# Attention tail reworked: whole-graph context scaling with a transposed reciprocal, a 12-slot turned-probability ring, and a new PSUM bank assignment

A Trainium2 kernel in raw Bass, reviewed for correctness before it was run.

## The reference

~~~python
import numpy as np
import jax
import jax.numpy as jnp
def _softmax(x, axis=-1):
    return jax.nn.softmax(x, axis=axis)
def _gelu(x):
    return jax.nn.gelu(x, approximate=True)
def _silu(x):
    return jax.nn.silu(x)
def _sigmoid(x):
    return jax.nn.sigmoid(x)
def _layernorm(x, axis=-1, eps=1e-05):
    m = jnp.mean(x, axis=axis, keepdims=True)
    v = jnp.var(x, axis=axis, keepdims=True)
    return (x - m) / jnp.sqrt(v + eps)
def _scatter_add(tgt, idx, src, axis=0):
    return tgt.at[idx].add(src)
def _segment_sum(src, seg, n):
    return jax.ops.segment_sum(src, seg, n)
kernel_name = 'mk_adj_resnorm_d1_adj_r2_4fe635'
def setup_inputs(seed: int=0):
    np.random.seed(seed)
    _w = jnp.asarray
    def _rec_inputs():
        import jax
        import jax.numpy as jnp
        _gk = jax.random.key(seed)
        x = 7.22e-05 + 1 * jax.random.normal(jax.random.fold_in(_gk, 1), (32, 256, 256), jnp.float32)
        _a = jax.random.bernoulli(jax.random.fold_in(_gk, 2), 0.0625, (32, 256, 256))
        _a = jnp.logical_or(_a, jnp.swapaxes(_a, -1, -2))
        _a = jnp.logical_or(_a, jnp.eye(256, dtype=bool))
        _af = _a.astype(jnp.float32)
        _af = _af * jax.random.uniform(jax.random.fold_in(_gk, 3), (32, 256, 256), jnp.float32, 0.05, 1)
        adj = _af
        return (x, adj)
    x, adj = _rec_inputs()
    def _L0_gnn_setup():
        import jax, jax.numpy as jnp
        import numpy as np
        EMBED_DIM = 256
        NUM_HEADS = 8
        HEAD_DIM = EMBED_DIM // NUM_HEADS
        SCALE = HEAD_DIM ** (-0.5)
        B, S = (16, 512)
        key = jax.random.key(seed)
        ks = jax.random.split(key, 12)
        init = lambda k, shape: jax.random.normal(k, shape, dtype=jnp.float32) * EMBED_DIM ** (-0.5)
        return {'x': jax.random.normal(ks[0], (B, S, EMBED_DIM), dtype=jnp.float32), 'adj_matrix': jax.random.uniform(ks[1], (B, S, S), dtype=jnp.float32), 'bond_matrix': jax.random.uniform(ks[2], (B, S, S), dtype=jnp.float32), 'Wq': init(ks[3], (EMBED_DIM, EMBED_DIM)), 'bq': jnp.zeros((EMBED_DIM,), jnp.float32), 'Wk': init(ks[4], (EMBED_DIM, EMBED_DIM)), 'bk': jnp.zeros((EMBED_DIM,), jnp.float32), 'Wv': init(ks[5], (EMBED_DIM, EMBED_DIM)), 'bv': jnp.zeros((EMBED_DIM,), jnp.float32), 'Wo': init(ks[6], (EMBED_DIM, EMBED_DIM)), 'bo': jnp.zeros((EMBED_DIM,), jnp.float32), 'seq_len': S}
    _L0_gnn_all = _L0_gnn_setup()
    _L0_gnn_in = {k: v for k, v in _L0_gnn_all.items() if k in ('Wq', 'bq', 'Wk', 'bk', 'Wv', 'bv', 'Wo', 'bo')}
    del _L0_gnn_all
    return {'x': x, 'adj': adj, 'L0_gnn_Wq': _L0_gnn_in['Wq'], 'L0_gnn_bq': _L0_gnn_in['bq'], 'L0_gnn_Wk': _L0_gnn_in['Wk'], 'L0_gnn_bk': _L0_gnn_in['bk'], 'L0_gnn_Wv': _L0_gnn_in['Wv'], 'L0_gnn_bv': _L0_gnn_in['bv'], 'L0_gnn_Wo': _L0_gnn_in['Wo'], 'L0_gnn_bo': _L0_gnn_in['bo']}
def reference(x, adj, L0_gnn_Wq, L0_gnn_bq, L0_gnn_Wk, L0_gnn_bk, L0_gnn_Wv, L0_gnn_bv, L0_gnn_Wo, L0_gnn_bo):
    import jax
    import jax.numpy as jnp
    def _L0_gnn_ref(x, adj_matrix, bond_matrix, Wq, bq, Wk, bk, Wv, bv, Wo, bo, seq_len):
        import jax, jax.numpy as jnp
        import numpy as np
        EMBED_DIM = 256
        NUM_HEADS = 8
        HEAD_DIM = EMBED_DIM // NUM_HEADS
        SCALE = HEAD_DIM ** (-0.5)
        B, S = (16, 512)
        b = x.shape[0]
        def proj(W, bias):
            y = jnp.einsum('bse,fe->bsf', x, W) + bias
            return y.reshape(b, seq_len, NUM_HEADS, HEAD_DIM).transpose(0, 2, 1, 3)
        q, k, v = (proj(Wq, bq), proj(Wk, bk), proj(Wv, bv))
        scores = jnp.einsum('bhqd,bhkd->bhqk', q, k) * SCALE
        mask = (adj_matrix + bond_matrix)[:, None, :, :]
        scores = scores * mask
        attn = jax.nn.softmax(scores, axis=-1)
        ctx = jnp.einsum('bhqk,bhkd->bhqd', attn, v)
        ctx = ctx.transpose(0, 2, 1, 3).reshape(b, seq_len, EMBED_DIM)
        return jnp.einsum('bse,fe->bsf', ctx, Wo) + bo
    x = _layernorm(x + _L0_gnn_ref(x, adj, adj, L0_gnn_Wq, L0_gnn_bq, L0_gnn_Wk, L0_gnn_bk, L0_gnn_Wv, L0_gnn_bv, L0_gnn_Wo, L0_gnn_bo, 256), axis=-1)
    return x
_drawn_inputs = setup_inputs
def setup_inputs(seed=0):
    import zlib
    import numpy as np
    out = dict(_drawn_inputs(seed))
    spreads = {'L0_gnn_bq': (0.0, 0.457),
     'L0_gnn_bk': (0.0, 0.57),
     'L0_gnn_bv': (0.0, 0.1),
     'L0_gnn_bo': (0.0, 0.1)}
    factors = {}
    for name, (base, spread) in spreads.items():
        noise = np.random.default_rng([zlib.crc32(name.encode()), seed]).standard_normal(out[name].shape)
        drawn = base * np.exp(spread * noise) if base else spread * noise
        out[name] = jnp.asarray(drawn.astype(out[name].dtype))
    for name, factor in factors.items():
        out[name] = (out[name] * factor).astype(out[name].dtype)
    return out
~~~

## The kernel before

This version passed the check below.

~~~python
from contextlib import ExitStack
import concourse.bass as bass
from concourse import mybir
from concourse.alu_op_type import AluOpType as ALU
ACT = mybir.ActivationFunctionType
AXIS = mybir.AxisListType
F32 = mybir.dt.float32
F32R = mybir.dt.float32r
P = 128
B, S, E = 32, 256, 256
H, D = 8, 32
T = S // P
J = P // D
PAIRS = B // 2
EPS = 1e-5
LOWEST = -3.4028234e38
FACTOR = 2.0 * float(D) ** -0.5
RING = 4
KQ_SLOTS = {(0, 7): (0, 0), (1, 0): (0, 1), (1, 3): (1, 0), (1, 4): (1, 1),
            (1, 7): (2, 0), (0, 0): (2, 1), (0, 3): (3, 0), (0, 4): (3, 1)}
KQ_CUT_SLOTS = {(1, 1): 0, (1, 5): 1, (0, 1): 2, (0, 5): 3}
X_SLOTS = {(0, 4): 0, (0, 5): 1}
ON_ACT = (4,)
TERMS = [(a, b, t) for a, b in ((0, 0), (0, 1), (1, 0)) for t in range(T)]
def build(nc, x, x_t, adj, adj_t, wq, wk, wv, wo, bq, bk, bv, bo, out):
    ctx = ExitStack()
    with ctx:
        def sb(name, shape, dt=F32):
            return ctx.enter_context(nc.sbuf_tensor(name, shape, dt))
        def bank(name):
            return ctx.enter_context(nc.psum_tensor(name, [P, 512], F32))
        def sem(name):
            return ctx.enter_context(nc.semaphore(name))
        xt = sb("xt", [P, T, 2 * S])
        xt_parts = sb("xt_parts", [P, 2, 2, T, 2 * S], F32R)
        xr = sb("xr", [P, 2, 2, T, E])
        adj_rows = sb("adj_rows", [P, 2, 2, T, S])
        w_parts = sb("w_parts", [P, 2, 4, T, E], F32R)
        b_q, b_k, b_v = (sb(f"b_{n}", [P, T]) for n in "qkv")
        b_o = sb("b_o", [1, E])
        bias = sb("bias", [P, E])
        whole = sb("whole", [P, 2, 512])
        parts = sb("parts", [P, 4, T * 512], F32R)
        stack = sb("stack", [P, 2, 2, J, T * 512], F32R)
        v = sb("v", [P, 2, 2, T, E])
        top = sb("top", [P, 2, H, T])
        low_top = sb("low_top", [P, 2, H, T])
        sums = sb("sums", [P, 2, H, T])
        shares = sb("shares", [P, 2, H, T])
        probs = sb("probs", [P, RING, T * S])
        turned_probs = sb("turned_probs", [P, H, T * S])
        inverse = sb("inverse", [P, S])
        context = sb("context", [P, 2, S])
        ctx_parts = sb("ctx_parts", [P, 2, 2, 2, S], F32R)
        y = sb("y", [P, 2, T, E])
        stats = sb("stats", [P, T, 6])
        mean_var = sb("mean_var", [P, T, 2])
        scale = sb("scale", [P, 4, T])
        result = sb("result", [P, 2, T, E])
        ident = sb("ident", [P, P])
        ones = sb("ones", [1, P])
        w_whole = turned_probs[:, 4:8, :].rearrange("p w (t e) -> p w t e", t=T)
        row_bank = [bank(f"row_bank{n}") for n in range(2)]
        turn_bank = [bank(f"turn_bank{n}") for n in range(2)]
        ctx_bank = bank("ctx_bank")
        proj_bank = bank("proj_bank")
        out_bank = bank("out_bank")
        v_bank = bank("v_bank")
        weight_in = [sem(f"weight_in_{n}") for n in "kqvo"]
        biases_in = sem("biases_in")
        x_in, adj_in, stored = (
            [sem(f"{name}{n}") for n in range(2)] for name in ("x_in", "adj_in", "stored"))
        xt_in, xt_high, xt_low = sem("xt_in"), sem("xt_high"), sem("xt_low")
        w_high, w_cut = sem("w_high"), sem("w_cut")
        stacked = [[[sem(f"stacked{n}_{w}_{j}") for j in range(J)] for w in "kq"] for n in range(2)]
        cleared, ident_cleared, ident_ready = sem("cleared"), sem("ident_cleared"), sem("ident_ready")
        bias_made, bias_ready = sem("bias_made"), sem("bias_ready")
        kq_made, kq_out, kq_high, kq_low = sem("kq_made"), sem("kq_out"), sem("kq_high"), sem("kq_low")
        v_made, v_ready = sem("v_made"), sem("v_ready")
        rows_made, rows_used, top_ready = sem("rows_made"), sem("rows_used"), sem("top_ready")
        probs_ready, turned = sem("probs_ready"), sem("turned")
        moved_dve, moved_act = sem("moved_dve"), sem("moved_act")
        shares_ready = sem("shares_ready")
        ctx_made, inverted, ctx_ready = sem("ctx_made"), sem("inverted"), sem("ctx_ready")
        ctx_high, ctx_low = sem("ctx_high"), sem("ctx_low")
        out_made, y_ready, stats_ready, mean_ready = (
            sem("out_made"), sem("y_ready"), sem("stats_ready"), sem("mean_ready"))
        var_added, sd_inverted, scale_ready = sem("var_added"), sem("sd_inverted"), sem("scale_ready")
        x_ready, result_ready = sem("x_ready"), sem("result_ready")
        def flat(tile):
            return tile.rearrange("p a b c -> p (a b c)")
        out_d = out.rearrange("b (t p) e -> b p t e", p=P)
        def wait(eng, what, value):
            if value > 0:
                eng.wait_ge(what, value)
        def head(pair, which, o, b):
            j, t = o // T, o % T
            return stack[:, pair % 2, which, j, t * 512 + b * S:t * 512 + (b + 1) * S]
        def kq_bank(pair, c):
            return (*row_bank, *turn_bank)[c] if pair == 0 else proj_bank
        def wait_moved(eng, g, o):
            if o < 0:
                g, o = g - 1, o + H
            if o in ON_ACT:
                wait(eng, moved_act, len(ON_ACT) * g + ON_ACT.index(o) + 1)
            else:
                wait(eng, moved_dve, (H - len(ON_ACT)) * g + o + 1 - sum(n < o for n in ON_ACT))
        def stack_first(eng, copy, which, j):
            eng.wait_ge(kq_low, 2 * which + 2)
            for group in range(J):
                part = group % 2 if which == 0 else group // 2
                copy(stack[D * group:D * (group + 1), 0, which, j, :],
                     parts[D * j:D * (j + 1), 2 * which + part, :]).then_inc(stacked[0][which][j], 16)
        def run_steps(step):
            for g in range(-4, B + 3):
                step(g)
        def is_graph(g):
            return 0 <= g < B
        def is_pair(g):
            return 0 <= g // 2 < PAIRS
        def kq_ahead(g, o, slots):
            if g % 2:
                return 3
            return 4 if (0, o) in slots and slots is KQ_SLOTS and o == 7 else 2
        block = ctx.enter_context(nc.Block())
        @block.sync
        def _(sp):
            sp.dma_start(xt[:].rearrange("p t s -> p (t s)"), x_t[0]).then_inc(xt_in, 16)
            for n, dram in enumerate((wk, wq, wv, wo)):
                sp.dma_start(w_whole[:, n], dram).then_inc(weight_in[n], 16)
                if n == 0:
                    for tile, bias_dram in ((b_k, bk), (b_q, bq)):
                        sp.dma_start(tile[:], bias_dram).then_inc(biases_in, 16)
            for tile, dram in ((b_v, bv), (b_o, bo)):
                sp.dma_start(tile[:], dram).then_inc(biases_in, 16)
            def step(g):
                if g % 2 == 0 or not is_pair(g + 3):
                    return
                pair = (g + 3) // 2
                if g + 5 < 2 * PAIRS:
                    wait(sp, xt_low, 2 * pair + 2)
                    sp.dma_start(xt[:].rearrange("p t s -> p (t s)"), x_t[pair + 1]).then_inc(xt_in, 16)
                for which in range(1 if g == -3 else 2):
                    wait(sp, kq_low, 4 * pair + 2 * which + 2)
                    for j in range(J - 1 if g == -3 else J):
                        wait(sp, rows_made, 8 * g + 2 * j + 2)
                        for group in range(J):
                            part = group % 2 if which == 0 else group // 2
                            sp.dma_start(stack[D * group:D * (group + 1), pair % 2, which, j, :].bitcast(F32),
                                         parts[D * j:D * (j + 1), 2 * which + part, :].bitcast(F32)
                                         ).then_inc(stacked[pair % 2][which][j], 16)
            run_steps(step)
        @block.tensor
        def _(pe):
            def rows(n, o):
                if o % T == 0:
                    for which in range(2):
                        pe.wait_ge(stacked[(n // 2) % 2][which][o // T],
                                   (n // 4) * (J * 16) + J * 16)
                wait(pe, rows_used, 8 * n + o - 1)
                if n == 0 and o == 0:
                    pe.wait_ge(kq_out, 4)
                q, key = head(n // 2, 1, o, n % 2), head(n // 2, 0, o, n % 2)
                for t in range(T):
                    last = nc.tensor.matmul(row_bank[o % 2][:, t * S:(t + 1) * S], q[:, t * P:(t + 1) * P], key,
                                            start=(t == 0), stop=True, skip_group_check=True)
                last.then_inc(rows_made, 1)
            def turn_probs(g, o):
                pe.wait_ge(probs_ready, 8 * g + o + 1)
                if g == 0 and o == 0:
                    pe.wait_ge(ident_ready, 1)
                wait_moved(pe, g, o - 2)
                for t in range(T):
                    for c in range(T):
                        last = nc.tensor.transpose(turn_bank[o % 2][:, c * S + t * P:c * S + (t + 1) * P],
                                                   probs[:, o % RING, t * S + c * P:t * S + (c + 1) * P], ident[:])
                last.then_inc(turned, 1)
            def project_kq(pair, c, half_):
                if c == 0:
                    pe.wait_ge((xt_high, xt_low)[half_], 2 * pair + 2)
                if half_ == 0:
                    if pair == 0:
                        if c in (0, 2):
                            pe.wait_ge(w_cut, c // 2 + 1)
                    else:
                        pe.wait_ge(kq_out, 4 * pair + c)
                features = slice((c % 2) * P, (c % 2 + 1) * P)
                terms = len(TERMS) // 2
                for n, (b, a, t) in enumerate(TERMS[half_ * terms:(half_ + 1) * terms]):
                    last = nc.tensor.matmul(kq_bank(pair, c)[:], w_parts[:, a, c // 2, t, features],
                                            xt_parts[:, pair % 2, b, t, :], start=(half_ == 0 and n == 0),
                                            stop=(half_ == 1 and n == terms - 1), skip_group_check=True)
                if half_ == 1:
                    last.then_inc(kq_made, 1)
            def project_v(n):
                if n == 0:
                    pe.wait_ge(w_cut, 3)
                wait(pe, v_ready, n)
                for tile in range(T):
                    nodes = slice((n % 2) * S + tile * P, (n % 2) * S + (tile + 1) * P)
                    for i, (a, c, t) in enumerate(TERMS):
                        last = nc.tensor.matmul(v_bank[:, tile * E:(tile + 1) * E],
                                                xt_parts[:, (n // 2) % 2, a, t, nodes],
                                                w_parts[:, c, 2, t, :], start=(tile == 0 and i == 0),
                                                stop=(i == len(TERMS) - 1), skip_group_check=True)
                last.then_inc(v_made, 1)
            def turn_shares(g, half_):
                pe.wait_ge(shares_ready, 2 * g + half_ + 1)
                wait(pe, ctx_ready, 2 * g + half_)
                for t in range(T):
                    for o in range(J * half_, J * half_ + J):
                        c = D * (o % J)
                        nc.tensor.matmul(ctx_bank[c:c + D, S + t * P:S + (t + 1) * P],
                                         shares[:, g % 2, o, t:t + 1].to_broadcast([P, D]), ident[:], start=True, stop=True,
                                         tile_position=(0, c), skip_group_check=True)
            def weigh_v(g, half_):
                if half_ == 0:
                    pe.wait_ge(v_ready, g + 1)
                for o in (J * half_ + J - 1, *(n for n in ON_ACT if n // J == half_)):
                    wait_moved(pe, g, o)
                for t in range(T):
                    for o in range(J * half_, J * half_ + J):
                        c = D * (o % J)
                        last = nc.tensor.matmul(ctx_bank[c:c + D, 0:S], v[:, (g // 2) % 2, g % 2, t, o * D:(o + 1) * D],
                                                turned_probs[:, o, t * S:(t + 1) * S], start=(t == 0), stop=(t == T - 1),
                                                tile_position=(0, c), skip_group_check=True)
                last.then_inc(ctx_made, 1)
            def project_out(g):
                pe.wait_ge(ctx_low, 2 * g + 2)
                wait(pe, y_ready, g)
                for n in range(T):
                    nodes = slice(n * P, (n + 1) * P)
                    for i, (a, b, f) in enumerate(TERMS):
                        last = nc.tensor.matmul(out_bank[:, n * E:(n + 1) * E], ctx_parts[:, g % 2, a, f, nodes],
                                                w_parts[:, b, 3, f, :], start=(n == 0 and i == 0),
                                                stop=(i == len(TERMS) - 1), skip_group_check=True)
                last.then_inc(out_made, 1)
            def make_bias():
                pe.wait_ge(cleared, 1)
                pe.wait_ge(biases_in, 4 * 16)
                pe.wait_ge(weight_in[3], 16)
                nc.tensor.matmul(out_bank[:, 0:E], ones[0:1, :], b_o[:], start=True, stop=False)
                for f in range(T):
                    last = nc.tensor.matmul(out_bank[:, 0:E], b_v[:, f:f + 1].to_broadcast([P, P]),
                                            w_whole[:, 3, f, :], start=False, stop=(f == T - 1))
                last.then_inc(bias_made, 1)
            def step(g):
                if g == -2:
                    make_bias()
                for o in range(H):
                    if is_graph(g):
                        turn_probs(g, o)
                    if o < 5 and is_graph(g):
                        rows(g, o + 3)
                    if o >= 5 and is_graph(g + 1):
                        rows(g + 1, o - 5)
                    if (g % 2, o) in KQ_SLOTS:
                        ahead = kq_ahead(g, o, KQ_SLOTS)
                        if is_pair(g + ahead):
                            project_kq((g + ahead) // 2, *KQ_SLOTS[g % 2, o])
                    if o == 1 and is_graph(g - 1):
                        turn_shares(g - 1, 1)
                        weigh_v(g - 1, 1)
                    if o == 2 and is_graph(g + 1):
                        project_v(g + 1)
                    if o == 5 and is_graph(g):
                        turn_shares(g, 0)
                        weigh_v(g, 0)
                    if o == 6 and is_graph(g - 1):
                        project_out(g - 1)
            run_steps(step)
        @block.vector
        def _(dve):
            def reduce_rows(n, o):
                if o == 0:
                    dve.wait_ge(adj_in[(n // 2) % 2], (n // 4) * 16 + 16)
                wait(dve, turned, 8 * n + o - RING + 1)
                dve.wait_ge(rows_made, 8 * n + o + 1)
                for t in range(T):
                    last = nc.vector.tensor_tensor_reduce(
                        probs[:, o % RING, t * S:(t + 1) * S], row_bank[o % 2][:, t * S:(t + 1) * S],
                        adj_rows[:, (n // 2) % 2, n % 2, t, :], FACTOR, LOWEST, ALU.mult, ALU.max,
                        top[:, n % 2, o, t:t + 1])
                last.then_inc(rows_used, 1)
            def lower_top(n, o):
                dve.wait_ge(rows_used, 8 * n + o + 1)
                nc.vector.tensor_reduce(low_top[:, n % 2, o, :], top[:, n % 2, o, :].unsqueeze(2), AXIS.X, ALU.max,
                                        negate=True).then_inc(top_ready, 1)
            def move_turned(g, o):
                dve.wait_ge(turned, 8 * g + o + 1)
                wait(dve, ctx_made, 2 * g - 1 + o // J)
                nc.vector.tensor_copy(turned_probs[:, o, :], turn_bank[o % 2][:]).then_inc(moved_dve, 1)
            def divide(g, half_):
                dve.wait_ge(probs_ready, 8 * g + J * half_ + J)
                heads = slice(J * half_, J * half_ + J)
                nc.vector.reciprocal(shares[:, g % 2, heads, :], sums[:, g % 2, heads, :]).then_inc(shares_ready, 1)
            def scale_context(g, half_):
                dve.wait_ge(inverted, 2 * g + half_ + 1)
                wait(dve, ctx_low, 2 * g + half_ - 1)
                nc.vector.tensor_tensor(context[:, half_, :], ctx_bank[:, 0:S], inverse[:],
                                        ALU.mult).then_inc(ctx_ready, 1)
            def add_residual(g):
                dve.wait_ge(out_made, g + 1)
                dve.wait_ge(x_ready, g + 1)
                wait(dve, result_ready, g - 1)
                nc.vector.tensor_tensor(y[:, g % 2].rearrange("p t e -> p (t e)"), out_bank[:],
                                        xr[:, (g // 2) % 2, g % 2].rearrange("p t e -> p (t e)"),
                                        ALU.add).then_inc(y_ready, 1)
            def row_stats(g, t):
                dve.wait_ge(y_ready, g + 1)
                nc.vector.bn_stats(stats[:, t, :], y[:, g % 2, t, :]).then_inc(stats_ready, 1)
            def aggregate(g):
                dve.wait_ge(stats_ready, T * (g + 1))
                wait(dve, scale_ready, g)
                for t in range(T):
                    last = nc.vector.bn_aggr(mean_var[:, t, :], stats[:, t, :])
                last.then_inc(mean_ready, 1)
            nc.vector.memset(scale[:, 1, :], -0.5)
            nc.vector.memset(ones[:], 1.0).then_inc(cleared, 1)
            for n in range(4):
                high = w_parts[:, 0, n].rearrange("p t e -> p (t e)")
                tile = w_whole[:, n].rearrange("p t e -> p (t e)")
                dve.wait_ge(weight_in[n], 16)
                nc.vector.tensor_copy(high, tile).then_inc(w_high, 1)
                dve.wait_ge(w_high, n + 1)
                nc.vector.tensor_tensor(w_parts[:, 1, n].rearrange("p t e -> p (t e)"), tile, high.bitcast(F32),
                                        ALU.subtract).then_inc(w_cut, 1)
            dve.wait_ge(bias_made, 1)
            nc.vector.tensor_copy(bias[:], out_bank[:, 0:E]).then_inc(bias_ready, 1)
            for which, j in ((0, 3), (1, 0), (1, 2)):
                stack_first(dve, nc.vector.tensor_copy, which, j)
            def step(g):
                for o in range(H):
                    if o < 6 and is_graph(g):
                        reduce_rows(g, o + 2)
                    if o >= 6 and is_graph(g + 1):
                        reduce_rows(g + 1, o - 6)
                    if is_graph(g) and o not in ON_ACT:
                        move_turned(g, o)
                    if o < 6 and is_graph(g):
                        lower_top(g, o + 2)
                    if o >= 6 and is_graph(g + 1):
                        lower_top(g + 1, o - 6)
                    if o == 0 and is_graph(g - 1):
                        divide(g - 1, 1)
                    if o in (0, 1) and is_graph(g - 2):
                        row_stats(g - 2, o)
                    if o == 2 and is_graph(g - 2):
                        aggregate(g - 2)
                    if o == 3 and is_graph(g - 1):
                        scale_context(g - 1, 1)
                    if o == 4 and is_graph(g):
                        divide(g, 0)
                    if o == 6 and is_graph(g):
                        scale_context(g, 0)
                    if o == 7 and is_graph(g - 1):
                        add_residual(g - 1)
            run_steps(step)
        @block.scalar
        def _(act):
            def load_masks(pair):
                wait(act, rows_used, 16 * (pair - 1))
                act.dma_start(flat(adj_rows[:, pair % 2]), adj[pair]).then_inc(adj_in[pair % 2], 16)
            def load_x(pair):
                wait(act, y_ready, 2 * (pair - 1))
                act.dma_start(flat(xr[:, pair % 2]), x[pair]).then_inc(x_in[pair % 2], 16)
            def exp(n, o):
                act.wait_ge(top_ready, 8 * n + o + 1)
                for t in range(T):
                    tile = probs[:, o % RING, t * S:(t + 1) * S]
                    last = nc.scalar.activation(tile, tile, ACT.Exp, bias=low_top[:, n % 2, o, t:t + 1],
                                                accum_out=sums[:, n % 2, o, t:t + 1])
                last.then_inc(probs_ready, 1)
            def move_turned(g, o):
                act.wait_ge(turned, 8 * g + o + 1)
                wait(act, ctx_made, 2 * g - 1 + o // J)
                if g == 0:
                    act.wait_ge(bias_ready, 1)
                nc.scalar.copy(turned_probs[:, o, :], turn_bank[o % 2][:]).then_inc(moved_act, 1)
            def copy_inverse(g, half_):
                act.wait_ge(ctx_made, 2 * g + half_ + 1)
                wait(act, ctx_ready, 2 * g + half_)
                nc.scalar.copy(inverse[:], ctx_bank[:, S:2 * S]).then_inc(inverted, 1)
            def cut_x(pair, t):
                if t == 0:
                    act.wait_ge(xt_in, 16 * pair + 16)
                    wait(act, v_made, 2 * pair - 2)
                nc.scalar.copy(xt_parts[:, pair % 2, 0, t, :], xt[:, t, :]).then_inc(xt_high, 1)
            def read_kq(pair, c):
                act.wait_ge(kq_made, 4 * pair + c + 1)
                wait(act, kq_low, 4 * pair + c - 1)
                if pair == 0 and c == 0:
                    act.wait_ge(biases_in, 4 * 16)
                b = (b_k if c < 2 else b_q)[:, c % 2:c % 2 + 1]
                nc.scalar.activation(whole[:, c % 2, :], kq_bank(pair, c)[:], ACT.Identity, bias=b).then_inc(kq_out, 1)
            def copy_v(n):
                act.wait_ge(v_made, n + 1)
                nc.scalar.copy(v[:, (n // 2) % 2, n % 2].rearrange("p t e -> p (t e)"),
                               v_bank[:]).then_inc(v_ready, 1)
            def store(g):
                act.wait_ge(result_ready, g + 1)
                act.dma_start(out_d[g], result[:, g % 2]).then_inc(stored[g % 2], 16)
            for n in range(2):
                act.sem_inc(stored[n], 16)
            nc.scalar.preload_act_table_set("natural_log_exp_and_others")
            def step(g):
                for o in range(H):
                    if g == -2 and o == 6:
                        stack_first(act, nc.scalar.copy, 1, 1)
                        stack_first(act, nc.scalar.copy, 1, 3)
                    if o < 7 and is_graph(g):
                        exp(g, o + 1)
                    if o == 7 and is_graph(g + 1):
                        exp(g + 1, 0)
                    if is_graph(g) and o in ON_ACT:
                        move_turned(g, o)
                    if o == 1 and g % 2 == 0 and is_pair(g + 2):
                        load_masks((g + 2) // 2)
                    if o == 2 and g % 2 == 0 and is_pair(g):
                        load_x(g // 2)
                    if (g % 2, o) in KQ_CUT_SLOTS:
                        ahead = kq_ahead(g, o, KQ_CUT_SLOTS)
                        if is_pair(g + ahead):
                            read_kq((g + ahead) // 2, KQ_CUT_SLOTS[g % 2, o])
                    if o == 2 and is_graph(g - 1):
                        copy_inverse(g - 1, 1)
                    if o == 3 and is_graph(g + 1):
                        copy_v(g + 1)
                    if (g % 2, o) in X_SLOTS and is_pair(g + 4):
                        cut_x((g + 4) // 2, X_SLOTS[g % 2, o])
                    if o == 6 and is_graph(g):
                        copy_inverse(g, 0)
                    if o == 7 and is_graph(g - 2):
                        store(g - 2)
            run_steps(step)
            for n in range(2):
                act.wait_ge(stored[n], 16 * (B // 2) + 16)
        @block.gpsimd
        def _(pool):
            def cut_kq(pair, c):
                cut = slice((c % 2) * 512, (c % 2 + 1) * 512)
                pool.wait_ge(kq_out, 4 * pair + c + 1)
                if c % 2 == 0:
                    if pair > 0:
                        for j in range(J):
                            pool.wait_ge(stacked[(pair - 1) % 2][c // 2][j], ((pair - 1) // 2 + 1) * (J * 16))
                nc.gpsimd.tensor_copy(parts[:, 2 * (c // 2), cut], whole[:, c % 2, :]).then_inc(kq_high, 1)
                pool.wait_ge(kq_high, 4 * pair + c + 1)
                nc.gpsimd.tensor_tensor(parts[:, 2 * (c // 2) + 1, cut], whole[:, c % 2, :],
                                        parts[:, 2 * (c // 2), cut].bitcast(F32),
                                        ALU.subtract).then_inc(kq_low, 1)
            def low_x(pair, t):
                pool.wait_ge(xt_high, 2 * pair + t + 1)
                nc.gpsimd.tensor_tensor(xt_parts[:, pair % 2, 1, t, :], xt[:, t, :], xt_parts[:, pair % 2, 0, t, :].bitcast(F32),
                                        ALU.subtract).then_inc(xt_low, 1)
            def cut_context(g, half_):
                pool.wait_ge(ctx_ready, 2 * g + half_ + 1)
                wait(pool, out_made, g - 1)
                nc.gpsimd.tensor_copy(ctx_parts[:, g % 2, 0, half_, :], context[:, half_, :]).then_inc(ctx_high, 1)
                pool.wait_ge(ctx_high, 2 * g + half_ + 1)
                nc.gpsimd.tensor_tensor(ctx_parts[:, g % 2, 1, half_, :], context[:, half_, :],
                                        ctx_parts[:, g % 2, 0, half_, :].bitcast(F32), ALU.subtract).then_inc(ctx_low, 1)
            def add_bias(pair, b):
                if b == 0:
                    if pair == 0:
                        pool.wait_ge(bias_ready, 1)
                    pool.wait_ge(x_in[pair % 2], (pair // 2) * 16 + 16)
                tile = xr[:, pair % 2, b]
                nc.gpsimd.tensor_tensor(tile, tile, bias[:].unsqueeze(1).to_broadcast([P, T, E]),
                                        ALU.add).then_inc(x_ready, 1)
            def make_scale(g):
                pool.wait_ge(mean_ready, g + 1)
                wait(pool, result_ready, g)
                nc.gpsimd.tensor_scalar(scale[:, 0, :], mean_var[:, :, 1], EPS, 1.0, ALU.add,
                                        ALU.mult).then_inc(var_added, 1)
                pool.wait_ge(var_added, g + 1)
                nc.gpsimd.tensor_tensor(scale[:, 2, :], scale[:, 0, :], scale[:, 1, :],
                                        ALU.pow).then_inc(sd_inverted, 1)
                pool.wait_ge(sd_inverted, 2 * g + 1)
                nc.gpsimd.tensor_tensor(scale[:, 3, :], mean_var[:, :, 0], scale[:, 2, :],
                                        ALU.mult).then_inc(sd_inverted, 1)
                pool.wait_ge(sd_inverted, 2 * g + 2)
                nc.gpsimd.tensor_scalar(scale[:, 3, :], scale[:, 3, :], -1.0, 0.0, ALU.mult,
                                        ALU.add).then_inc(scale_ready, 1)
            def normalise(g):
                pool.wait_ge(scale_ready, g + 1)
                pool.wait_ge(stored[g % 2], g // 2 * 16 + 16)
                for t in range(T):
                    last = nc.gpsimd.tensor_scalar(result[:, g % 2, t, :], y[:, g % 2, t, :], scale[:, 2, t:t + 1],
                                                   scale[:, 3, t:t + 1], ALU.mult, ALU.add)
                last.then_inc(result_ready, 1)
            nc.gpsimd.memset(ident[:], 0.0).then_inc(ident_cleared, 1)
            pool.wait_ge(ident_cleared, 1)
            nc.gpsimd.affine_select(out=ident[:], in_=ident[:], compare_op=ALU.not_equal, fill=1.0, base=0,
                                    pattern=[[-1, P]], channel_multiplier=1).then_inc(ident_ready, 1)
            pool.wait_ge(cleared, 1)
            def step(g):
                for o in range(H):
                    if (g % 2, o) in KQ_CUT_SLOTS:
                        ahead = kq_ahead(g, o, KQ_CUT_SLOTS)
                        if is_pair(g + ahead):
                            cut_kq((g + ahead) // 2, KQ_CUT_SLOTS[g % 2, o])
                    if o == 3 and is_graph(g - 1):
                        cut_context(g - 1, 1)
                    if o == 3 and is_graph(g - 2):
                        make_scale(g - 2)
                    if (g % 2, o) in X_SLOTS and is_pair(g + 4):
                        low_x((g + 4) // 2, X_SLOTS[g % 2, o])
                    if o == 4 and is_graph(g - 2):
                        normalise(g - 2)
                    if o == 6 and is_graph(g):
                        add_bias(g // 2, g % 2)
                    if o == 7 and is_graph(g):
                        cut_context(g, 0)
            run_steps(step)
def kernel(x, adj, L0_gnn_Wq, L0_gnn_bq, L0_gnn_Wk, L0_gnn_bk, L0_gnn_Wv, L0_gnn_bv, L0_gnn_Wo, L0_gnn_bo):
    import numpy as np
    import concourse.bacc as bacc
    from concourse.bass_utils import run_bass_kernel_spmd
    def rows_in(w):
        return np.ascontiguousarray(w.transpose().reshape(T, P, -1).transpose(1, 0, 2))
    def by_tile(w):
        return w.reshape(J, T, D, -1).transpose(1, 0, 2, 3).reshape(w.shape)
    def pairs(a, order):
        a = a.reshape(PAIRS, 2, T, P, -1).transpose((0, 3, 1, 2, 4) if order == "b t" else (0, 3, 2, 1, 4))
        return np.ascontiguousarray(a.reshape(PAIRS, P, -1))
    x, adj = np.asarray(x), np.asarray(adj)
    wq, wk, wv, wo = (np.asarray(w) for w in (L0_gnn_Wq, L0_gnn_Wk, L0_gnn_Wv, L0_gnn_Wo))
    bq, bk, bv, bo = (np.asarray(b) for b in (L0_gnn_bq, L0_gnn_bk, L0_gnn_bv, L0_gnn_bo))
    data = {
        "x": pairs(x, "b t"),
        "x_t": pairs(x.transpose(0, 2, 1), "t b"),
        "adj": pairs(adj, "b t"),
        "adj_t": pairs(adj.transpose(0, 2, 1), "b t"),
        "wq": rows_in(by_tile(wq)),
        "wk": rows_in(by_tile(wk)),
        "wv": rows_in(wv),
        "wo": rows_in(wo),
        "bq": np.ascontiguousarray(by_tile(bq).reshape(T, P).transpose()),
        "bk": np.ascontiguousarray(by_tile(bk).reshape(T, P).transpose()),
        "bv": np.ascontiguousarray(bv.reshape(T, P).transpose()),
        "bo": bo.reshape(1, E),
    }
    nc = bacc.Bacc("TRN2", target_bir_lowering=False, num_devices=1)
    args = [nc.dram_tensor(f"in_{n}", a.shape, F32, kind="ExternalInput").ap() for n, a in data.items()]
    out = nc.dram_tensor("out", (B, S, E), F32, kind="ExternalOutput").ap()
    build(nc, *args, out)
    r = run_bass_kernel_spmd(nc, [{f"in_{n}": a for n, a in data.items()}], core_ids=[0])
    return r.results[0]["out"]
~~~

## The change

The change handles each graph's context once instead of in two four-head halves. Both halves of the weighted values fill one PSUM bank. The softmax reciprocals are widened on GpSimd and turned by four PE transposes into a bank of their own, so one scale, one copy and one cut serve all eight heads. Turned probabilities move to a ring of twelve slots so that the next graph can start before the previous one is consumed. The value projection shares the output projection's bank to free the bank that the reciprocals need.

~~~diff
--- before.py
+++ after.py
@@ -15,8 +15,9 @@
 EPS = 1e-5
 LOWEST = -3.4028234e38
 FACTOR = 2.0 * float(D) ** -0.5
 RING = 4
+TURNED = 12
 KQ_SLOTS = {(0, 7): (0, 0), (1, 0): (0, 1), (1, 3): (1, 0), (1, 4): (1, 1),
             (1, 7): (2, 0), (0, 0): (2, 1), (0, 3): (3, 0), (0, 4): (3, 1)}
 KQ_CUT_SLOTS = {(1, 1): 0, (1, 5): 1, (0, 1): 2, (0, 5): 3}
 X_SLOTS = {(0, 4): 0, (0, 5): 1}
@@ -47,26 +48,28 @@
         low_top = sb("low_top", [P, 2, H, T])
         sums = sb("sums", [P, 2, H, T])
         shares = sb("shares", [P, 2, H, T])
         probs = sb("probs", [P, RING, T * S])
-        turned_probs = sb("turned_probs", [P, H, T * S])
-        inverse = sb("inverse", [P, S])
-        context = sb("context", [P, 2, S])
+        turned_probs = sb("turned_probs", [P, TURNED, T * S])
+        wide = sb("wide", [P, T, H, D])
+        inverse = sb("inverse", [P, 2 * S])
+        context = sb("context", [P, 2 * S])
         ctx_parts = sb("ctx_parts", [P, 2, 2, 2, S], F32R)
         y = sb("y", [P, 2, T, E])
         stats = sb("stats", [P, T, 6])
         mean_var = sb("mean_var", [P, T, 2])
         scale = sb("scale", [P, 4, T])
         result = sb("result", [P, 2, T, E])
         ident = sb("ident", [P, P])
         ones = sb("ones", [1, P])
-        w_whole = turned_probs[:, 4:8, :].rearrange("p w (t e) -> p w t e", t=T)
+        w_whole = turned_probs[:, 8:12, :].rearrange("p w (t e) -> p w t e", t=T)
         row_bank = [bank(f"row_bank{n}") for n in range(2)]
         turn_bank = [bank(f"turn_bank{n}") for n in range(2)]
         ctx_bank = bank("ctx_bank")
+        inv_bank = bank("inv_bank")
         proj_bank = bank("proj_bank")
         out_bank = bank("out_bank")
-        v_bank = bank("v_bank")
+        v_bank = out_bank
         weight_in = [sem(f"weight_in_{n}") for n in "kqvo"]
         biases_in = sem("biases_in")
         x_in, adj_in, stored = (
             [sem(f"{name}{n}") for n in range(2)] for name in ("x_in", "adj_in", "stored"))
@@ -79,9 +82,9 @@
         v_made, v_ready = sem("v_made"), sem("v_ready")
         rows_made, rows_used, top_ready = sem("rows_made"), sem("rows_used"), sem("top_ready")
         probs_ready, turned = sem("probs_ready"), sem("turned")
         moved_dve, moved_act = sem("moved_dve"), sem("moved_act")
-        shares_ready = sem("shares_ready")
+        shares_ready, widened, inv_made = sem("shares_ready"), sem("widened"), sem("inv_made")
         ctx_made, inverted, ctx_ready = sem("ctx_made"), sem("inverted"), sem("ctx_ready")
         ctx_high, ctx_low = sem("ctx_high"), sem("ctx_low")
         out_made, y_ready, stats_ready, mean_ready = (
             sem("out_made"), sem("y_ready"), sem("stats_ready"), sem("mean_ready"))
@@ -194,8 +197,9 @@
                     last.then_inc(kq_made, 1)
             def project_v(n):
                 if n == 0:
                     pe.wait_ge(w_cut, 3)
+                wait(pe, y_ready, n - 2)
                 wait(pe, v_ready, n)
                 for tile in range(T):
                     nodes = slice((n % 2) * S + tile * P, (n % 2) * S + (tile + 1) * P)
                     for i, (a, c, t) in enumerate(TERMS):
@@ -203,32 +207,34 @@
                                                 xt_parts[:, (n // 2) % 2, a, t, nodes],
                                                 w_parts[:, c, 2, t, :], start=(tile == 0 and i == 0),
                                                 stop=(i == len(TERMS) - 1), skip_group_check=True)
                 last.then_inc(v_made, 1)
-            def turn_shares(g, half_):
-                pe.wait_ge(shares_ready, 2 * g + half_ + 1)
-                wait(pe, ctx_ready, 2 * g + half_)
-                for t in range(T):
-                    for o in range(J * half_, J * half_ + J):
-                        c = D * (o % J)
-                        nc.tensor.matmul(ctx_bank[c:c + D, S + t * P:S + (t + 1) * P],
-                                         shares[:, g % 2, o, t:t + 1].to_broadcast([P, D]), ident[:], start=True, stop=True,
-                                         tile_position=(0, c), skip_group_check=True)
-            def weigh_v(g, half_):
-                if half_ == 0:
-                    pe.wait_ge(v_ready, g + 1)
-                for o in (J * half_ + J - 1, *(n for n in ON_ACT if n // J == half_)):
+            def turn_shares(g):
+                pe.wait_ge(widened, g + 1)
+                wait(pe, inverted, g)
+                for half_ in range(2):
+                    for t in range(T):
+                        last = nc.tensor.transpose(inv_bank[:, half_ * S + t * P:half_ * S + (t + 1) * P],
+                                                   wide[:, t].rearrange("p h d -> p (h d)")[:, half_ * P:(half_ + 1) * P],
+                                                   ident[:])
+                last.then_inc(inv_made, 1)
+            def weigh_v(g):
+                pe.wait_ge(v_ready, g + 1)
+                wait(pe, ctx_ready, g)
+                for o in (H - 1, *ON_ACT):
                     wait_moved(pe, g, o)
-                for t in range(T):
-                    for o in range(J * half_, J * half_ + J):
-                        c = D * (o % J)
-                        last = nc.tensor.matmul(ctx_bank[c:c + D, 0:S], v[:, (g // 2) % 2, g % 2, t, o * D:(o + 1) * D],
-                                                turned_probs[:, o, t * S:(t + 1) * S], start=(t == 0), stop=(t == T - 1),
-                                                tile_position=(0, c), skip_group_check=True)
+                for half_ in range(2):
+                    for t in range(T):
+                        for o in range(J * half_, J * half_ + J):
+                            c = D * (o % J)
+                            last = nc.tensor.matmul(ctx_bank[c:c + D, half_ * S:(half_ + 1) * S],
+                                                    v[:, (g // 2) % 2, g % 2, t, o * D:(o + 1) * D],
+                                                    turned_probs[:, (H * g + o) % TURNED, t * S:(t + 1) * S], start=(t == 0),
+                                                    stop=(t == T - 1), tile_position=(0, c), skip_group_check=True)
                 last.then_inc(ctx_made, 1)
             def project_out(g):
-                pe.wait_ge(ctx_low, 2 * g + 2)
-                wait(pe, y_ready, g)
+                pe.wait_ge(ctx_low, g + 1)
+                pe.wait_ge(v_ready, min(g + 3, B))
                 for n in range(T):
                     nodes = slice(n * P, (n + 1) * P)
                     for i, (a, b, f) in enumerate(TERMS):
                         last = nc.tensor.matmul(out_bank[:, n * E:(n + 1) * E], ctx_parts[:, g % 2, a, f, nodes],
@@ -258,15 +264,12 @@
                         ahead = kq_ahead(g, o, KQ_SLOTS)
                         if is_pair(g + ahead):
                             project_kq((g + ahead) // 2, *KQ_SLOTS[g % 2, o])
                     if o == 1 and is_graph(g - 1):
-                        turn_shares(g - 1, 1)
-                        weigh_v(g - 1, 1)
+                        turn_shares(g - 1)
+                        weigh_v(g - 1)
                     if o == 2 and is_graph(g + 1):
                         project_v(g + 1)
-                    if o == 5 and is_graph(g):
-                        turn_shares(g, 0)
-                        weigh_v(g, 0)
                     if o == 6 and is_graph(g - 1):
                         project_out(g - 1)
             run_steps(step)
         @block.vector
@@ -287,19 +290,19 @@
                 nc.vector.tensor_reduce(low_top[:, n % 2, o, :], top[:, n % 2, o, :].unsqueeze(2), AXIS.X, ALU.max,
                                         negate=True).then_inc(top_ready, 1)
             def move_turned(g, o):
                 dve.wait_ge(turned, 8 * g + o + 1)
-                wait(dve, ctx_made, 2 * g - 1 + o // J)
-                nc.vector.tensor_copy(turned_probs[:, o, :], turn_bank[o % 2][:]).then_inc(moved_dve, 1)
-            def divide(g, half_):
-                dve.wait_ge(probs_ready, 8 * g + J * half_ + J)
-                heads = slice(J * half_, J * half_ + J)
-                nc.vector.reciprocal(shares[:, g % 2, heads, :], sums[:, g % 2, heads, :]).then_inc(shares_ready, 1)
-            def scale_context(g, half_):
-                dve.wait_ge(inverted, 2 * g + half_ + 1)
-                wait(dve, ctx_low, 2 * g + half_ - 1)
-                nc.vector.tensor_tensor(context[:, half_, :], ctx_bank[:, 0:S], inverse[:],
-                                        ALU.mult).then_inc(ctx_ready, 1)
+                wait(dve, ctx_made, (H * g + o - TURNED) // H + 1)
+                nc.vector.tensor_copy(turned_probs[:, (H * g + o) % TURNED, :], turn_bank[o % 2][:]).then_inc(moved_dve, 1)
+            def divide(g):
+                dve.wait_ge(probs_ready, H * g + H)
+                wait(dve, widened, g - 1)
+                nc.vector.reciprocal(shares[:, g % 2], sums[:, g % 2]).then_inc(shares_ready, 1)
+            def scale_context(g):
+                dve.wait_ge(ctx_made, g + 1)
+                dve.wait_ge(inverted, g + 1)
+                wait(dve, ctx_low, g)
+                nc.vector.tensor_tensor(context[:], ctx_bank[:], inverse[:], ALU.mult).then_inc(ctx_ready, 1)
             def add_residual(g):
                 dve.wait_ge(out_made, g + 1)
                 dve.wait_ge(x_ready, g + 1)
                 wait(dve, result_ready, g - 1)
@@ -341,19 +344,15 @@
                         lower_top(g, o + 2)
                     if o >= 6 and is_graph(g + 1):
                         lower_top(g + 1, o - 6)
                     if o == 0 and is_graph(g - 1):
-                        divide(g - 1, 1)
+                        divide(g - 1)
                     if o in (0, 1) and is_graph(g - 2):
                         row_stats(g - 2, o)
                     if o == 2 and is_graph(g - 2):
                         aggregate(g - 2)
                     if o == 3 and is_graph(g - 1):
-                        scale_context(g - 1, 1)
-                    if o == 4 and is_graph(g):
-                        divide(g, 0)
-                    if o == 6 and is_graph(g):
-                        scale_context(g, 0)
+                        scale_context(g - 1)
                     if o == 7 and is_graph(g - 1):
                         add_residual(g - 1)
             run_steps(step)
         @block.scalar
@@ -372,16 +371,14 @@
                                                 accum_out=sums[:, n % 2, o, t:t + 1])
                 last.then_inc(probs_ready, 1)
             def move_turned(g, o):
                 act.wait_ge(turned, 8 * g + o + 1)
-                wait(act, ctx_made, 2 * g - 1 + o // J)
-                if g == 0:
-                    act.wait_ge(bias_ready, 1)
-                nc.scalar.copy(turned_probs[:, o, :], turn_bank[o % 2][:]).then_inc(moved_act, 1)
-            def copy_inverse(g, half_):
-                act.wait_ge(ctx_made, 2 * g + half_ + 1)
-                wait(act, ctx_ready, 2 * g + half_)
-                nc.scalar.copy(inverse[:], ctx_bank[:, S:2 * S]).then_inc(inverted, 1)
+                wait(act, ctx_made, (H * g + o - TURNED) // H + 1)
+                nc.scalar.copy(turned_probs[:, (H * g + o) % TURNED, :], turn_bank[o % 2][:]).then_inc(moved_act, 1)
+            def copy_inverse(g):
+                act.wait_ge(inv_made, g + 1)
+                wait(act, ctx_ready, g)
+                nc.scalar.copy(inverse[:], inv_bank[:]).then_inc(inverted, 1)
             def cut_x(pair, t):
                 if t == 0:
                     act.wait_ge(xt_in, 16 * pair + 16)
                     wait(act, v_made, 2 * pair - 2)
@@ -422,15 +419,13 @@
                         ahead = kq_ahead(g, o, KQ_CUT_SLOTS)
                         if is_pair(g + ahead):
                             read_kq((g + ahead) // 2, KQ_CUT_SLOTS[g % 2, o])
                     if o == 2 and is_graph(g - 1):
-                        copy_inverse(g - 1, 1)
+                        copy_inverse(g - 1)
                     if o == 3 and is_graph(g + 1):
                         copy_v(g + 1)
                     if (g % 2, o) in X_SLOTS and is_pair(g + 4):
                         cut_x((g + 4) // 2, X_SLOTS[g % 2, o])
-                    if o == 6 and is_graph(g):
-                        copy_inverse(g, 0)
                     if o == 7 and is_graph(g - 2):
                         store(g - 2)
             run_steps(step)
             for n in range(2):
@@ -452,15 +447,20 @@
             def low_x(pair, t):
                 pool.wait_ge(xt_high, 2 * pair + t + 1)
                 nc.gpsimd.tensor_tensor(xt_parts[:, pair % 2, 1, t, :], xt[:, t, :], xt_parts[:, pair % 2, 0, t, :].bitcast(F32),
                                         ALU.subtract).then_inc(xt_low, 1)
-            def cut_context(g, half_):
-                pool.wait_ge(ctx_ready, 2 * g + half_ + 1)
+            def spread_shares(g):
+                pool.wait_ge(shares_ready, g + 1)
+                wait(pool, inv_made, g)
+                nc.gpsimd.tensor_copy(wide[:].rearrange("p t h d -> p h t d"),
+                                      shares[:, g % 2].unsqueeze(3).to_broadcast([P, H, T, D])).then_inc(widened, 1)
+            def cut_context(g):
+                high, low = (ctx_parts[:, g % 2, n].rearrange("p f s -> p (f s)") for n in range(2))
+                pool.wait_ge(ctx_ready, g + 1)
                 wait(pool, out_made, g - 1)
-                nc.gpsimd.tensor_copy(ctx_parts[:, g % 2, 0, half_, :], context[:, half_, :]).then_inc(ctx_high, 1)
-                pool.wait_ge(ctx_high, 2 * g + half_ + 1)
-                nc.gpsimd.tensor_tensor(ctx_parts[:, g % 2, 1, half_, :], context[:, half_, :],
-                                        ctx_parts[:, g % 2, 0, half_, :].bitcast(F32), ALU.subtract).then_inc(ctx_low, 1)
+                nc.gpsimd.tensor_copy(high, context[:]).then_inc(ctx_high, 1)
+                pool.wait_ge(ctx_high, g + 1)
+                nc.gpsimd.tensor_tensor(low, context[:], high.bitcast(F32), ALU.subtract).then_inc(ctx_low, 1)
             def add_bias(pair, b):
                 if b == 0:
                     if pair == 0:
                         pool.wait_ge(bias_ready, 1)
@@ -495,24 +495,24 @@
                                     pattern=[[-1, P]], channel_multiplier=1).then_inc(ident_ready, 1)
             pool.wait_ge(cleared, 1)
             def step(g):
                 for o in range(H):
+                    if o == 0 and is_graph(g - 1):
+                        spread_shares(g - 1)
                     if (g % 2, o) in KQ_CUT_SLOTS:
                         ahead = kq_ahead(g, o, KQ_CUT_SLOTS)
                         if is_pair(g + ahead):
                             cut_kq((g + ahead) // 2, KQ_CUT_SLOTS[g % 2, o])
                     if o == 3 and is_graph(g - 1):
-                        cut_context(g - 1, 1)
+                        cut_context(g - 1)
                     if o == 3 and is_graph(g - 2):
                         make_scale(g - 2)
                     if (g % 2, o) in X_SLOTS and is_pair(g + 4):
                         low_x((g + 4) // 2, X_SLOTS[g % 2, o])
                     if o == 4 and is_graph(g - 2):
                         normalise(g - 2)
                     if o == 6 and is_graph(g):
                         add_bias(g // 2, g % 2)
-                    if o == 7 and is_graph(g):
-                        cut_context(g, 0)
             run_steps(step)
 def kernel(x, adj, L0_gnn_Wq, L0_gnn_bq, L0_gnn_Wk, L0_gnn_bk, L0_gnn_Wv, L0_gnn_bv, L0_gnn_Wo, L0_gnn_bo):
     import numpy as np
     import concourse.bacc as bacc
~~~

## The check

The check is the build for the chip, then a run in the instruction-level simulator with its race detector on. The run must end, and the outputs must be finite and agree with the reference within bounds. The ways it can end:

A. it passes
B. a data race: two accesses to the same memory (SBUF, PSUM or DRAM) that nothing orders, a PSUM bank conflict among them
C. a semaphore race: a wait that different increments can meet, or an increment or clear that is not ordered with a wait and can change what the wait sees
D. deadlock or hang: instructions wait on each other for ever, whether the build finds the cycle, the simulator stops, or the run times out
E. NaN or inf turns up in an output or on the way
F. wrong values: finite, but they differ from the reference by more than the check allows
G. a read of memory that was never written or still holds another tile's data, or an access out of bounds
H. the build refuses the kernel: no space, an operand or instruction that the hardware rules do not allow, or a check of the builder such as low-precision accumulation
I. the chip stops the program with an error

## The review, before the run

**Capacity.** PSUM holds 2 row + 2 turn + ctx + inv + proj + out = 8 banks. SBUF comes to about 206.5 KB per partition, under the roughly 208 KiB (212,992 bytes) that is usable. The change adds only two semaphores.

**`turned_probs` ring.** Index k = 8g+o reuses the slot of k-12, which belongs to graph (k-12)//8. The wait `(H * g + o - TURNED) // H + 1` gives 0 or less for k<12, 1 at k=12 and 2 at k=20. `ctx_made` now rises once per graph, so the counts match. `weigh_v(g-1)` runs at PE step g, o=1, before the o>=4 moves that need it, so there is no cycle.

**`w_whole` in slots 8–11.** These are first overwritten by DVE at g=1, o=0..3. DVE's own weight reads come earlier in its stream and are covered by its later `rows_made` waits, since PE raises `rows_made` only after its `stacked` wait on a DVE copy made after those reads; PE's read in `make_bias` precedes DVE's `bias_made` wait. ACT first touches slot 8 at g=2, after `ctx_made`. Dropping its `bias_ready` wait is safe.

**Reciprocal path.**
- `shares`: `divide(g)` waits `widened` g-1, which covers the g-2 reader.
- `wide`: `spread_shares(g)` waits `inv_made` g.
- `inv_bank`: `turn_shares(g)` waits `inverted` g.
- `inverse`: `copy_inverse(g)` waits `ctx_ready` g.
- Layout: the transpose puts head o%4, lane d on partition 32*(o%4)+d and the query on column half*256+t*128+p. This matches `ctx_bank`.

**`ctx_bank`.** Half 1's `start` clears bits in quadrants where half 0 has already finished accumulating. The data stays. `weigh_v(g)` waits `ctx_ready` g before overwriting.

**`context` and `ctx_parts`.** The waits on `ctx_low` g and `out_made` g-1 are right for one increment per graph.

**Shared `out_bank`, steady state.** PE order is project_v(n), project_out(n-2), project_v(n+1).
- `project_v(n)` follows `project_out(n-3)`; `y_ready` n-2 covers its reader.
- `project_out(g)` follows `project_v(g+2)`; `v_ready` min(g+3, B) covers that reader, and the clamp holds for the last graphs.

**Shared `out_bank`, start-up: the least trusted place.** The bank has a third user. `make_bias` writes `out_bank[:, 0:E]` at PE step -2, and DVE reads it with `nc.vector.tensor_copy(bias[:], out_bank[:, 0:E])`, raising `bias_ready`. Formerly the next writer was `project_out(0)`, long afterwards. Now it is `project_v(0)` at step -1, o=2, whose tile 0 writes columns 0:256 of the same bank.

Its waits are `w_cut` 3, `y_ready` -2 (skipped) and `v_ready` 0 (skipped). DVE's third `w_cut` comes before the bias copy in its stream, so it proves nothing about that copy.

Other waits PE meets between `make_bias` and `project_v(0)`:
- `xt_high` 4 and `kq_out` 4, at `project_kq(1,0,0)`, step -2, o=7. Both come from ACT, which has so far waited only on `xt_in`, `kq_made`, `kq_low` and `biases_in`.
- `xt_low` 4, at step -1, o=0. It comes from Pool, whose only earlier DVE wait is `cleared`.

DVE's increments after the bias copy begin with `bias_ready` and the `stack_first` semaphores. PE first sees one of the latter in `rows(0,0)` at step -1, o=5. Pool first sees one in `cut_kq(1,0)` at step -1, o=1, after it has already given `xt_low` 4. Pool's `bias_ready` wait is at step 0, o=6. No chain therefore runs from the bias copy to `project_v(0)`.

In time the copy probably finishes early, so values would likely be right, but the write-after-read on PSUM is unordered. The Trainium skill's PSUM page asks for semaphore guards per bank and quadrant. A `bias_ready` wait at n == 0 would close it.

**Deadlock.** Stepping the five streams over step g, o=0..7 found no cycle.

Chances: A 13%, B 79%, C 1%, D 2%, E 0.5%, F 2%, G 0.5%, H 1.5%, I 0.5%.

Forecast: B

## The result

The version failed with a data race.

~~~text
PsumBankConflict: PSUM bank conflict (core 0): PE WRITE(out_bank) and the earlier DVE READ(out_bank) both use PSUM bank 7, partitions 0-31, and nothing orders them: the earlier instruction is DVE instruction #11 and engine PE is only synchronized with DVE instructions through #8. Two engines may not access one 2048-byte PSUM bank within the same 32-partition quadrant at the same time, reads included and whether or not their bytes overlap (here partitions 0-127 on DVE and 0-127 on PE): the bank is one single-ported RAM per partition and the hardware does not arbitrate. On trn2 the NEFF runs to completion and NRT reports TRAINIUM_NC_ERROR_TYPE_PSUM_COLLISION (NRT_EXEC_COMPLETED_WITH_ERR, code 1004), a colliding read can return corrupted data and a colliding Activation or DVE write is mostly dropped; measured for every pairing of a PE write, an Activation read or write and a DVE read or write in one block, clean across quadrants and across banks. Order the two with a semaphore wait, or put them on different banks. (neuron-cc's scheduler fences such pairs, in a pass concourse does not run; Tile serializes the accesses to each PSUM bank.)
Prior Instruction I-5514 : DVE TensorCopy wait:S[bias_made]>=1 out=[dt.float32@bias_set:[[256, 128], [1, 256]]] in=[dt.float32@out_bank_set:[[512, 128], [1, 256]]]  update:S[bias_ready]++1
Current Instruction I-772 :  PE Matmult wait:S[w_cut]>=3 out=[dt.float32@out_bank_set:[[512, 128], [1, 256]]] in=[dt.float32r@w_parts_set+1024:[[4096, 128], [1, 256]], dt.float32r@xt_parts_set:[[4096, 128], [1, 128]]] start_tensor_calc=True stop_tensor_calc=False tile_size=(128, 128) tile_position=(0, 0) 
~~~

## The repair

A later version passed the same check. Against the failing version:

~~~diff
--- before.py
+++ after.py
@@ -198,6 +198,7 @@
             def project_v(n):
                 if n == 0:
                     pe.wait_ge(w_cut, 3)
+                    pe.wait_ge(bias_ready, 1)
                 wait(pe, y_ready, n - 2)
                 wait(pe, v_ready, n)
                 for tile in range(T):
~~~

## Why

**The fault.** The change sets `v_bank = out_bank`, which gives one PSUM bank three users. `make_bias` writes `out_bank[:, 0:E]` at PE step -2. DVE reads it with `nc.vector.tensor_copy(bias[:], out_bank[:, 0:E]).then_inc(bias_ready, 1)`. `project_v` writes the same bank from PE step -1, o=2 on. The new waits in `project_v` and `project_out` order the value projection against the output projection. No wait on PE's side orders the bias copy against the first value projection.

**What `project_v(0)` waits for.** It waits `w_cut` 3. The added `wait(pe, y_ready, n - 2)` has value -2 and `wait(pe, v_ready, n)` has value 0, and the helper `wait` drops both because it emits nothing unless `value > 0`.

**The message, counted out.** DVE's stream starts with two memsets, #1 and #2. The weight loop adds two instructions per weight: #3 and #4, #5 and #6, #7 and #8, #9 and #10. The bias copy is therefore #11. `w_cut` reaches 3 at #8, which is exactly the "only synchronized with DVE instructions through #8". Even `w_cut` 4, raised at #10, would not cover #11.

The PE instruction reported is the first matmul of `project_v(0)`. It carries the wait on `w_cut` 3. It reads `w_parts_set+1024`, the high part of weight index 2 (2 × 512 elements), and `xt_parts_set` from its start. Banks taken in code order put `out_bank` at number 7, as printed.

**No indirect order.** Before this point PE also waits, for pair 1, on `xt_high` 4, `kq_out` 4 and `xt_low` 4. These come from ACT and Pool, neither of which has by then waited for a DVE increment made by #11 or a later instruction. The first PE wait that implies the copy is on a `stacked` semaphore in `rows(0, 0)`, at step -1, o=5, three slots later.

**Why the earlier version was safe.** `v_bank` was a bank of its own. The next writer of `out_bank` after the bias was `project_out(0)`, at step 1, o=6. Before it PE passes `rows(0, 0)`, whose `stacked` wait covers a DVE copy made after the bias copy.

**The repair.** One line, `pe.wait_ge(bias_ready, 1)` under `n == 0`, is the whole difference. It makes PE wait on the increment attached to the reading instruction itself, so the bank is rewritten only after the read has completed. All later writes to the bank follow in PE's own stream. This is a cure, not a way round the checker.

It cannot form a cycle. The bias copy needs only `bias_made`, which PE raises at step -2, and DVE's weight cuts before it. `bias_ready` is never lowered, so Pool's own wait on it is unaffected.

The rest of the change stays as it was: the twelve-slot ring, the widened reciprocals, the single scale of `ctx_bank`, and the loss of ACT's `bias_ready` wait. The passing run with them intact shows that they do not fail the check once this wait is in place. ACT's dropped wait sat at step 0, o=4, too late to order step -1.

**Not settled.** No run shows whether the two accesses would overlap in time, or what the failing version's output values would have been.

## On a chip

It is a real hazard: the Trainium skill's PSUM page says that two engines on one bank and 32-partition quadrant at once raise a collision that is not arbitrated, with mostly wrong data for the colliding reader, which here is the copy that fills `bias`. The harm needs the copy to overlap the value projection's writes or to come after them, and nothing shown says whether this kernel's timing would give either.

## The review in hindsight

The forecast was right, and so was the named place. The deciding step was to treat the merged bank as having three users and to test the start-up separately from the steady state: "The bank has a third user."

It then evaluated the waits at n = 0 and found that `y_ready` -2 and `v_ready` 0 are skipped. It saw that the third `w_cut` comes before the bias copy in DVE's stream. Following ACT's and Pool's increments closed off an indirect order. The tool's #8 and #11 are the same argument in instruction numbers. The wait it proposed, on `bias_ready` at n == 0, is the repair that passed.

## What to carry to other kernels

When two PSUM tensors are merged into one bank, list every user of either one, one-off start-up uses included, and find for each access, reads included, the wait that orders it after the other engines' last accesses. Evaluate the waits of the first trips with real numbers, since a helper that drops values of zero or less leaves those trips with no guard from that wait. Of the engine that raised it, a semaphore value covers at most the instructions up to the one that raised it, so an earlier increment from the same engine says nothing about a later read.
